# A change to a kernel

A Trainium2 kernel in raw Bass. Each change is traced through the code before it is run; then its result is given, and at the end why.

## The inputs

From the reference program:

~~~python
kernel_name = 'mk_flamingo_gated_d1_seqx_r4_e969a6'
~~~

The reference program's inputs, by name, type and shape:

~~~text
x: float32 [4, 512, 256]
ctx_1024: float32 [4, 512, 256]
g_xattn: float32 [1]
g_ffn: float32 [1]
L0_xattn_igate_w: float32 [8, 768]
L0_xattn_igate_b: float32 [8]
L0_xattn_fgate_w: float32 [8, 768]
L0_xattn_fgate_b: float32 [8]
L0_xattn_ln_scale: float32 [256]
L0_ffn_gate_w: float32 [8, 256]
L0_ffn_lb_bias: float32 [8]
L0_ffn_w1: float32 [8, 256, 256]
L0_ffn_w2: float32 [8, 256, 256]
L0_ffn_cfc: float32 [256, 256]
L0_ffn_cproj: float32 [256, 256]
~~~

## The kernel

This version passes the check below. Parts that the changes do not touch are left out, as marked.

~~~python
from contextlib import ExitStack
import numpy as np
import concourse.bass as bass
from concourse import mybir
F32 = mybir.dt.float32
I32 = mybir.dt.int32
U32 = mybir.dt.uint32
BF16 = mybir.dt.bfloat16
ALU = mybir.AluOpType
ACT = mybir.ActivationFunctionType
AX = mybir.AxisListType
P = 128
B, S, D = 4, 512, 256
NH, DH = 8, 32
C = S // P
KC = D // P
NBH = B * NH
HG = NH // 4
DV = DH + 1
GV = 4 * DV
E = 8
# ... lines 22 to 26 left out
UNIT = 256
HALF = UNIT // P
BLOCKS = T // UNIT + 1
REGION = BLOCKS * UNIT
NU = (2 * T + E * (UNIT - 1)) // UNIT
ROW = 2 * D
CHUNKS = B * C
SEG = CHUNKS * E
# ... lines 35 to 41 stand in the diff
LOWEST = -3.0e38
HIGHEST = 3.0e38
LEAST = -2.0 ** -126
def gated_block(nc, x, ctx, ctxT, experts, gate_w, gate_b, row, route_w, parts, xs, ys, out):
    es = ExitStack()
    with es:
        def sb(name, shape, dt=F32):
            return es.enter_context(nc.sbuf_tensor(name, shape, dt))
        def sem(name):
            return es.enter_context(nc.semaphore(name))
        x_all = sb("x_all", [P, B, C, D])
        qT2 = sb("qT2", [P, 2, B, KC, S], BF16)
# ... lines 54 to 70 left out
        def img(b):
            return img01[:, b] if b < 2 else (img2, img3)[b - 2]
        def row_words(b):
            return img(b).rearrange("p c d -> p (c d)").bitcast(F32).rearrange("p (c d) -> p c d", c=C)
# ... lines 75 to 89 left out
        neg_half = sb("neg_half", [P, C])
        eps_c = sb("eps_c", [P, C])
# ... lines 92 to 94 left out
        ln_gain = sb("ln_gain", [P, D])
# ... lines 96 to 113 left out
        q_tok = sb("q_tok", [P, 2, C, D])
        st2 = sb("st2", [P, 2, C, 6])
        mv2 = sb("mv2", [P, 2, C, 2])
# ... lines 117 to 123 stand in the diff
        state2 = sb("state2", [P, 2, HG, C - 1, GV], BF16)
        carried = sb("carried", [P, C, GV])
        h_sum = sb("h_sum", [P, C, NH, DV])
        norm = sb("norm", [P, 3, C, NH])
        h_n = sb("h_n", [P, C, D])
        zeros_c = h_n[:, 0].bitcast(BF16)
        lo_rows = p_sb[0:NBH, 0:2]
        xn_b = [q_tok[:, 0]] * 3 + [d_sb[:].rearrange("p a s -> p (a s)").rearrange("p (c d) -> p c d", c=C)]
# ... lines 132 to 161 left out
        slot = sb("slot", [P, B, 2, C], I32)
# ... lines 163 to 169 left out
        zeros_s = sb("zeros_s", [P, SEG])
        cum = sb("cum", [P, B, C, E])
# ... lines 172 to 180 left out
        unit_row_i = sb("unit_row_i", [P, NU], I32)
        unit_diag = sb("unit_diag", [NU, NU])
        slot_block_i = sb("slot_block_i", [P, 2 * CHUNKS], I32)
        slot_block = sb("slot_block", [P, 2 * CHUNKS])
# ... lines 185 to 198 stand in the diff
        LOGITS, PLACES, COUNTS, SUMS = 0, 64, 128, (C - 1) * GV
        bank = [es.enter_context(nc.psum_tensor(f"bank{i}", [P, 512], F32)) for i in range(8)]
        l_x = [sem(f"l_x{b}") for b in range(B)]
        l_kT = [sem(f"l_kT{b}") for b in range(B)]
        l_ctx = [sem(f"l_ctx{b}") for b in range(B)]
# ... lines 204 to 206 left out
        g_step = sem("g_step")
# ... lines 208 to 211 left out
        mv1_ok, var1_ok, rs1_ok, q_ok, qT_psum = (sem(n) for n in ("mv1_ok", "var1_ok", "rs1_ok", "q_ok", "qT_psum"))
# ... lines 213 to 216 left out
        ones_v_ok, zero_ok, sel_ok = sem("ones_v_ok"), sem("zero_ok"), sem("sel_ok")
        k_hi_ok, q_hi_ok, q_lo_ok, neg1_ok, decay_wide_ok, gate_lo_ok = (
            sem(n) for n in ("k_hi_ok", "q_hi_ok", "q_lo_ok", "neg1_ok", "decay_wide_ok", "gate_lo_ok"))
        k_lo_ok = [sem(f"k_lo_ok{b}") for b in range(B)]
        am_hi_ok, am_rest_ok, neg_m_ok = sem("am_hi_ok"), sem("am_rest_ok"), sem("neg_m_ok")
        l_pad = [sem(f"l_pad{h}") for h in range(HG)]
        state_hi_ok, state_lo_ok = sem("state_hi_ok"), sem("state_lo_ok")
        k_wt_ok, d_ok, exp_ok, qk_ok, p_ok, pv_ok = (
# ... lines 225 to 232 stand in the diff
        row_hi_ok, row_ok = sem("row_hi_ok"), sem("row_ok")
        centred_ok, logit_psum, logit_ok, probs_ok = (sem(n) for n in ("centred_ok", "logit_psum", "logit_ok", "probs_ok"))
        chosen_ok, pos_psum, pos_free, slot_ok = (sem(n) for n in ("chosen_ok", "pos_psum", "pos_free", "slot_ok"))
        route_const, table_ok = sem("route_const"), sem("table_ok")
# ... lines 237 to 240 left out
        sent = sem("sent")
        l_unit = [sem(f"l_unit{i}") for i in range(XB)]
        u_up, u_relu, u_sq_hi, u_sq, u_sq_lo, u_down, u_y = (
            sem(n) for n in ("u_up", "u_relu", "u_sq_hi", "u_sq", "u_sq_lo", "u_down", "u_y"))
        y_out = [sem(f"y_out{i}") for i in range(YB)]
# ... lines 246 to 252 stand in the diff
        def _(sp):
            def load_x(b):
                sp.dma_start(x_all[:, b], x[b].rearrange("(c p) d -> p c d", p=P)).then_inc(l_x[b], 16)
            def load_kT(b):
                sp.dma_start(kT_stage[:, b], ctxT[b].rearrange("(k p) s -> p k s", p=P)).then_inc(l_kT[b], 16)
            def load_expert(b, i):
                sp.dma_start(w_stage[:, i], experts[:, 3 * (b - 1) + i]).then_inc(l_w[i], 16)
            load_x(0)
            sp.dma_start(gate_raw[:], gate_w.rearrange("p j (g h) -> p j g h", g=2)).then_inc(l_gate, 16)
            sp.dma_start(consts[:], row.to_broadcast([P, D + E + 2])).then_inc(l_consts, 16)
# ... lines 263 to 268 left out
            for b in range(B):
                for c in range(C):
                    sp.dma_start(vaug[:, b, c, :, 0:DH], ctx[b, c * P:(c + 1) * P, :].rearrange("p (h d) -> p h d", h=NH))\
                        .then_inc(l_ctx[b], 16)
            for i in range(3):
                load_expert(1, i)
            def pad_group(b, hg):
# ... lines 276 to 282 stand in the diff
            pad_group(0, 1)
            def store_parts(b):
                sp.wait_ge(k_lo_ok[b], 1)
                for i, tile in enumerate((kT2, qT2)):
                    if i == 1:
                        sp.wait_ge(q_hi_ok, KC * (b + 1))
                        sp.wait_ge(q_lo_ok, KC * (b + 1))
                    sp.dma_start(parts[b - 1, i].rearrange("t p f -> p t f"), tile[:, :, b].rearrange("p t k s -> p t (k s)")).then_inc(parted, 16)
            for b in range(1, B):
                store_parts(b)
            def next_group(b, hg):
                sp.wait_ge(qk_ok, (b - 1) * NH + 4 * (hg + 1))
                for i, order in enumerate(((0, 0, 1), (0, 1, 0))):
                    for m, part in enumerate(order):
# ... lines 297 to 314 stand in the diff
                for c in range(C):
                    sp.dma_start_transpose(xT_part(b, slice(0, 2)).rearrange("p t k s -> p (t k) s")[:, :, c * P:(c + 1) * P],
                                           img(b)[:, c, :]).then_inc(turned[b], 16)
            turn_rows(0)
            turn_rows(1)
            sp.wait_ge(qk_ok, B * NH)
            turn_rows(2)
            turn_rows(3)
            def store(t):
                sp.wait_ge(y_ok, t + 1)
                sp.dma_start(out[t // C, t % C * P:(t % C + 1) * P], x_all[:, t // C, t % C]).then_inc(stored, 16)
            def first_row_of(u):
# ... lines 327 to 334 stand in the diff
                sp.dma_start_transpose(xu[:, u % XB].rearrange("p t k s -> p (t k) s"),
                                       xs.bitcast(BF16)[bass.ds(row0[u], UNIT), :]).then_inc(l_unit[u % XB], 16)
# ... lines 337 to 340 left out
            sp.wait_ge(stored, 16 * CHUNKS)
        @block.gpsimd
        def _(gp):
# ... lines 344 to 346 left out
            g.affine_select(out=ident[:], in_=ident[:], compare_op=ALU.not_equal, fill=1.0, base=0,
                            pattern=[[-1, P]], channel_multiplier=1).then_inc(ident_ok, 1)
# ... lines 349 to 352 left out
            def rsqrt(mv, rs, nb, var_ok, neg_ok, n, done):
                g.tensor_tensor(mv[:, :, 1], mv[:, :, 1], eps_c[:], ALU.add)
                g.tensor_tensor(mv[:, :, 0], mv[:, :, 0], minus1[:], ALU.mult).then_inc(var_ok, 1)
                gp.wait_ge(var_ok, n)
                g.tensor_tensor(rs, mv[:, :, 1], neg_half[:], ALU.pow).then_inc(neg_ok, 1)
                gp.wait_ge(neg_ok, n)
                g.tensor_tensor(nb, mv[:, :, 0], rs, ALU.mult).then_inc(done, 1)
# ... lines 360 to 373 left out
            for b in range(B):
                for gate in range(2):
                    at = gate * NBH + b * NH
# ... lines 377 to 381 left out
            def k_low(b):
                gp.wait_ge(k_hi_ok, 1)
                g.tensor_tensor(kT2[:, 1, b].rearrange("p k s -> p (k s)"), kT_stage[:, b].rearrange("p k s -> p (k s)"),
                                kT2[:, 0, b].rearrange("p k s -> p (k s)"), ALU.subtract).then_inc(k_lo_ok[b], 1)
# ... lines 386 to 391 stand in the diff
            gp.wait_ge(g_step, 8)
            for q in range(3):
                g.affine_select(out=pick3[:], in_=pick3[:], compare_op=ALU.not_equal, fill=1.0,
                                base=-NBH * q, pattern=[[-1, NBH]], channel_multiplier=1).then_inc(g_step, 1)
                gp.wait_ge(g_step, 9 + q)
            g.memset(ones_row[:], 1.0).then_inc(ones_ok, 1)
            g.affine_select(out=mask[:], in_=zeros_c.rearrange("p (c s) -> p c s", c=C),
                            compare_op=ALU.is_ge, fill=NEG, base=0,
                            pattern=[[0, C], [1, P]], channel_multiplier=-1).then_inc(const_ok, 1)
# ... lines 401 to 404 left out
            g.tensor_tensor(am_rest[:, 0], am[:, 0], am3[0:32, 0], ALU.subtract).then_inc(am_rest_ok, 1)
            gp.wait_ge(neg_m_ok, 1)
            g.tensor_tensor(rows[0:32].rearrange("p (c s) -> p c s", c=C),
                            am[:, 0].rearrange("p (c s) -> p c s", c=C),
# ... lines 409 to 425 stand in the diff
                    gp.wait_ge(xn_ok, t)
# ... lines 427 to 443 stand in the diff
                g.tensor_tensor(w_lo[:, e].rearrange("p a k d -> p (a k d)"),
                                w_stage[:, i].rearrange("p a k d -> p (a k d)"),
                                w_hi[:, e].rearrange("p a k d -> p (a k d)"), ALU.subtract).then_inc(w_ok, 1)
            gp.wait_ge(ex_ok, 1)
            gp.wait_ge(l_ctx[0], 16 * C)
# ... lines 449 to 461 stand in the diff
                            pattern=[[1, E], [-1, E]], channel_multiplier=0)
# ... lines 463 to 523 stand in the diff
                    gp.wait_ge(y_out[i], 16 * len(range(i, DONE[t], YB)))
                if t >= GB:
                    gp.wait_ge(y_ok, t - GB + 1)
                for k in range(2):
                    g.indirect_dma_start(
                        out=y_tok[:, t % GB, k, :], out_offset=None, in_=ys[0:DONE[t] * UNIT],
                        in_offset=bass.IndirectOffsetOnAxis(ap=slot_y[:, t // C, k, t % C:t % C + 1].bitcast(U32), axis=0))\
                        .then_inc(gathered[t % GB], 16)
        @block.tensor
        def _(pe):
            mm = nc.tensor.matmul
# ... lines 535 to 597 left out
            def head_values(b, j):
# ... lines 599 to 602 left out
                for c in range(C):
                    at = (c % 2) * UNIT + (j % 4) * DV
# ... lines 605 to 607 left out
            def group_state(b, hg):
                if hg == 0:
                    pe.wait_ge(k_wt_ok, b + 1)
                if isinstance(b, int) and b + hg == 0:
                    pe.wait_ge(decay_ok, 1)
                    pe.wait_ge(ones_v_ok, 1)
                    pe.wait_ge(l_ctx[0], 16 * C)
                    pe.wait_ge(l_bias, 32)
                    for k in range(KC):
                        mm(bank[7][:, SUMS:SUMS + E], vaug[:, 0, 0, 0, DH:DV].to_broadcast([P, P]), route[:, k, :],
                           start=(k == 0), stop=(k == KC - 1))
                if b + hg > 0:
# ... lines 620 to 626 stand in the diff
                pe.wait_ge(state_lo_ok, b * HG + hg + 1)
                if not isinstance(b, int) or b + hg > 0:
                    pe.wait_ge(comb_ok, b * HG + hg)
# ... lines 630 to 642 left out
            def router(b):
                pe.wait_ge(xT_f_ok, KC * (b + 1))
                for c in range(C):
                    for k in range(KC):
                        last = mm(bank[6 if b == 2 else 7][:, LOGITS + c * E:LOGITS + (c + 1) * E], xT_b[b][:, k, c * P:(c + 1) * P], route_c[:, k, :],
                                  start=(k == 0), stop=(k == KC - 1))
                last.then_inc(logit_psum, 1)
            def places(b):
                to = bank[6 if b == 2 else 7]
                pe.wait_ge(chosen_ok, b + 1)
                flat = chosen[:].rearrange("p c e -> p (c e)")
                mm(to[:, PLACES:PLACES + C * E], ltri[:], flat, start=True, stop=False)
                for c in range(C - 1):
                    n = C - 1 - c
                    mm(to[:, PLACES + (c + 1) * E:PLACES + C * E].rearrange("p (c e) -> p c e", c=n), ones_b[:],
                       chosen[:, c:c + 1, :].to_broadcast([P, n, E]), start=False, stop=(c == C - 2))
                for c in range(C):
                    n = C - c
                    last = mm(to[:, COUNTS + c * E:COUNTS + C * E].rearrange("p (c e) -> p c e", c=n), ones_b[:],
                              chosen[:, c:c + 1, :].to_broadcast([P, n, E]), start=(c == 0), stop=(c == C - 1))
                last.then_inc(pos_psum, 1)
# ... lines 664 to 692 stand in the diff
            pe.wait_ge(a_ok, 1)
            keep_busy(bank[1], 10)
# ... lines 695 to 731 left out
            def down(b):
                pe.wait_ge(hi_ok, KC * (b + 1))
                pe.wait_ge(lo_ok, KC * (b + 1))
                for c in range(C):
                    for h in range(KC):
                        for m, (s, w) in enumerate(((sq_hi, w_hi), (sq_hi, w_lo), (sq_lo, w_hi))):
                            at = (c % 2) * D
# ... lines 739 to 753 left out
            def unit_down(u, e):
# ... lines 755 to 758 left out
                for j in range(HALF):
                    for h in range(KC):
                        for m, (s, w) in enumerate(((unit_hi, w_hi), (unit_hi, w_lo), (unit_lo, w_hi))):
                            last = mm(bank[4 + u % 2][:, j * D:(j + 1) * D],
                                      s[:, u % HB, h, j * P:(j + 1) * P], w[:, e, 1, h, :],
                                      start=(h == 0 and m == 0), stop=(h == KC - 1 and m == MIXED - 1))
# ... lines 765 to 771 stand in the diff
            pe.wait_ge(pos_free, 2)
            router(2)
            up(1)
            places(2)
            transpose_x(3, (2, 3))
            pe.wait_ge(pos_free, 2)
# ... lines 778 to 806 left out
        def _(act):
# ... lines 808 to 811 left out
            def normalise(to, data, rs, nb, done, chunks=range(C)):
                for c in chunks:
                    last = s.activation(to[:, c, :], data[:, c, :], ACT.Identity, bias=nb[:, c:c + 1], scale=rs[:, c:c + 1])
                if done is not None:
                    last.then_inc(done, 1)
# ... lines 817 to 863 left out
            def high_part(b, i):
                e = 3 * (b - 1) + i
                act.wait_ge(l_w[i], 16 * b)
                s.activation(w_hi[:, e].rearrange("p a k d -> p (a k d)"),
                             w_stage[:, i].rearrange("p a k d -> p (a k d)"), ACT.Copy).then_inc(w_hi_ok, 1)
            def state_blocks(b, hg):
# ... lines 870 to 880 left out
                last.then_inc(masked_ok, 1)
            def state_high(b, hg):
                n = b * HG + hg
                act.wait_ge(state_ok, n + 1)
# ... lines 885 to 894 stand in the diff
                    if 0 < t < 3:
                        act.wait_ge(row_ok, t)
                    if t == 3:
                        act.wait_ge(p_ok, B * NH)
                normalise(xn_b[t], x_all[:, t], rs2[:, 1], nb2[:, 1], xn_ok if half else None, (2 * half, 2 * half + 1))
            def row_high(b):
                act.wait_ge(xn_ok, b + 1)
                if b == 2:
                    act.wait_ge(qk_ok, B * NH)
# ... lines 904 to 906 left out
            def copy_x(b, frm):
                for k in range(KC):
                    act.wait_ge(xT_psum, KC * b + k + 1)
                    if 0 < b < 3:
                        act.wait_ge(logit_psum, b)
                    if b == 3:
                        act.wait_ge(pv_ok, B * NH)
                    s.activation(xT_b[b][:, k, :], bank[frm[k]][:], ACT.Copy).then_inc(xT_f_ok, 1)
            def probabilities():
                act.wait_ge(logit_ok, B)
                s.activation(probs[:].rearrange("p b c e -> p (b c e)"), logits[:].rearrange("p b c e -> p (b c e)"),
                             ACT.Exp, scale=-1.0).then_inc(probs_ok, 1)
            def batch(b):
                for j in range(NH):
                    head_exp(b, j)
                    if j % 4 == 0:
# ... lines 923 to 939 stand in the diff
            def relu(b):
                if b == 0:
                    act.wait_ge(pv_ok, B * NH)
# ... lines 943 to 960 left out
            def first_root(i, n, mv_ok, t):
                act.wait_ge(mv_ok, t + 1)
                s.activation(root[:, n - 1, 0], mv2[:, i, :, 1], ACT.Ln, bias=eps_c[:, 0:1]).then_inc(ln_ok, 1)
                act.wait_ge(ln_ok, n)
# ... lines 965 to 973 stand in the diff
            relu(0)
# ... lines 975 to 981 stand in the diff
            relu(1)
            square(1)
# ... lines 984 to 1019 left out
        def _(dve):
            v = nc.vector
            steps = [0]
            def step(ins):
                steps[0] += 1
                ins.then_inc(v_step, 1)
                dve.wait_ge(v_step, steps[0])
# ... lines 1027 to 1146 left out
            def norm_divide(t):
                if t > 0:
                    dve.wait_ge(x1_ok, 2 * t)
                step(v.reciprocal(norm[:, 2], norm[:, 1]))
                v.tensor_tensor(h_n[:].rearrange("p c (h d) -> p (c h) d", h=NH),
# ... lines 1152 to 1160 stand in the diff
                for c in range(C):
                    last = v.bn_aggr(mv2[:, 0, c, :], st2[:, 0, c, :])
                last.then_inc(mvA_ok, 1)
            def statsB(t, half):
                dve.wait_ge(x1_ok, 2 * (t + 1))
                for c in (2 * half, 2 * half + 1):
                    last = v.bn_stats(st2[:, 1, c, :], x_all[:, t, c, :])
                last.then_inc(stB_ok, 1)
            def meanB(t):
                if t > 0:
                    dve.wait_ge(xn_ok, t)
                for c in range(C):
                    last = v.bn_aggr(mv2[:, 1, c, :], st2[:, 1, c, :])
                last.then_inc(mvB_ok, 1)
            def row_low(b):
                dve.wait_ge(row_hi_ok, b + 1)
                v.tensor_tensor(img(b)[:, :, D:2 * D], xn_b[b][:], img(b)[:, :, 0:D], ALU.subtract).then_inc(row_ok, 1)
            def read_logits(b):
                dve.wait_ge(logit_psum, b + 1)
                dve.wait_ge(rsB_ok, b + 1)
                raw = bank[6 if b == 2 else 7][:, LOGITS:LOGITS + C * E].rearrange("p (c e) -> p c e", c=C)
                v.tensor_tensor(logits[:, b], raw, rs2[:, 1].unsqueeze(2).to_broadcast([P, C, E]), ALU.mult).then_inc(logit_ok, 1)
            def choose(b):
# ... lines 1184 to 1196 left out
            def place(b):
                at = bank[6 if b == 2 else 7]
                base = first_row[:] if b == 0 else cum[:, b - 1, C - 1, :]
                base = base.unsqueeze(1).to_broadcast([P, C, E])
                if b == 0:
                    dve.wait_ge(route_const, 1)
                dve.wait_ge(pos_psum, b + 1)
                step(v.tensor_tensor(pos[:], at[:, PLACES:PLACES + C * E].rearrange("p (c e) -> p c e", c=C), base, ALU.add))
                v.tensor_tensor(cum[:, b], at[:, COUNTS:COUNTS + C * E].rearrange("p (c e) -> p c e", c=C), base, ALU.add)\
                    .then_inc(pos_free, 1)
# ... lines 1207 to 1218 stand in the diff
                for b in range(B):
                    step(v.scalar_tensor_tensor(picked[:], probs[:, b].unsqueeze(1).to_broadcast([P, 2, C, E]), HIGHEST,
                                                onehot[:, b], ALU.min, ALU.mult))
                    step(v.tensor_reduce(prob_k[:, :, b], picked[:], AX.X, ALU.add))
# ... lines 1223 to 1259 left out
            def return_rows():
                flat = slot[:].rearrange("p b k c -> p (b k c)")
                step(v.tensor_tensor(same_block[:], same_block[:], unit_row[:].unsqueeze(1).to_broadcast([P, 2 * CHUNKS, NU]), ALU.mult))
                step(v.tensor_reduce(slot_unit[:], same_block[:], AX.X, ALU.add))
# ... lines 1264 to 1329 stand in the diff
                dve.wait_ge(root_ok, n)
# ... lines 1331 to 1337 stand in the diff
                dve.wait_ge(stB_ok, 2 * (t + 1))
                meanB(t)
# ... lines 1340 to 1347 left out
            def accumulate(b):
                dve.wait_ge(down_ok, b + 1)
                for c in range(C):
                    at = (c % 2) * D
# ... lines 1352 to 1359 left out
            def unit_low(u):
# ... lines 1361 to 1364 left out
                v.tensor_tensor(unit_lo[:, u % HB].rearrange("p h s -> p (h s)"), unit_sq[:, u % 2],
                                unit_hi[:, u % HB].rearrange("p h s -> p (h s)"), ALU.subtract).then_inc(u_sq_lo, 1)
            def combine(t):
                b, c = t // C, t % C
                dve.wait_ge(gathered[t % GB], 32 * (t // GB + 1))
                step(v.scalar_tensor_tensor(x_all[:, b, c], y_tok[:, t % GB, 0], weight[:, 0, b, c:c + 1], x_all[:, b, c],
                                            ALU.mult, ALU.add))
# ... lines 1372 to 1405 stand in the diff
            accumulate(0)
            accumulate(1)
# ... lines 1408 to 1427 left out
def kernel(x, ctx_1024, g_xattn, g_ffn, L0_xattn_igate_w, L0_xattn_igate_b, L0_xattn_fgate_w, L0_xattn_fgate_b,
# ... lines 1429 to 1432 left out
    def halves(w):
# ... lines 1434 to 1451 left out
    xs = nc.dram_tensor("xs", (E * REGION + UNIT, D), F32).ap()
# ... lines 1453 to 1457 left out
~~~

## The check

Each version is built for the chip and then run in the instruction-level simulator with its race detector on. The run must end, and the outputs must be finite and agree with the reference within bounds. A version can fail by a data race, a semaphore race, a deadlock, NaN or inf, wrong values, a read of memory that it has not written, or a refusal by the build. The simulator fills memory that was never written with NaN and refuses most reads of bytes that still belong to an earlier tile.

## Change 1, to the kernel above

~~~diff
--- before.py
+++ after.py
@@ -35,7 +35,8 @@
 XB, YB, HB, GB = 4, 6, 4, 8
 DONE = [(2 * P * (t + 1) - E) // UNIT + E for t in range(CHUNKS)]
 ADD_LAG, EARLY = 15, 8
-RUN = UNIT * E // P
+CLEAR = 4 * P
+CLEARS = E * REGION // CLEAR
 LN_EPS, EPS, W_EPS = 1e-5, 1e-6, 1e-6
 SCALE = float(DH) ** -0.5
 NEG = -1e30
@@ -117,7 +118,7 @@
         rs2 = sb("rs2", [P, 2, C])
         nb2 = sb("nb2", [P, 2, C])
         minus1 = sb("minus1", [P, C])
-        k_wt = sb("k_wt", [P, C - 1, D])
+        k_wt = sb("k_wt", [P, 2, C - 1, D])
         heads = sb("heads", [P, 2 + PS, S])
         d_sb, p_sb = heads[:, 0:2], heads[:, 2:]
         state = sb("state", [P, HG, C - 1, GV])
@@ -185,14 +186,7 @@
         slot_unit = sb("slot_unit", [P, 2 * CHUNKS])
         slot_y = sb("slot_y", [P, B, 2, C], I32)
         same_block = h_sum[:].rearrange("p c h d -> p (c h d)")[:, 0:2 * CHUNKS * NU].rearrange("p (i u) -> p i u", u=NU)
-        fill_sel = sb("fill_sel", [P, E])
-        fill_step = sb("fill_step", [P, 1])
-        fill_step_i = sb("fill_step_i", [P, 1], I32)
-        run_row = sb("run_row", [P, E])
-        run_row_i = sb("run_row_i", [P, E], I32)
-        fill_at = sb("fill_at", [P, E])
-        fill_sum = sb("fill_sum", [P, 1])
-        fill_row = sb("fill_row", [P, 1], I32)
+        blank = sb("blank", [P, D])
         row_tab = sb("row_tab", [P, 1], I32)
         expert_tab = sb("expert_tab", [P, 1], I32)
         shared_banks = ((0, 1), (4, 5), (2, 3), (6, 7))
@@ -225,8 +219,8 @@
             sem(n) for n in ("k_wt_ok", "d_ok", "exp_ok", "qk_ok", "p_ok", "pv_ok"))
         local_ok, masked_ok, carry_ok, state_ok, inter_ok, scaled_ok, comb_ok = (
             sem(n) for n in ("local_ok", "masked_ok", "carry_ok", "state_ok", "inter_ok", "scaled_ok", "comb_ok"))
-        hn_ok, stA_ok, mvA_ok, rsA_ok, hl_ok, gained_ok, x1_ok = (
-            sem(n) for n in ("hn_ok", "stA_ok", "mvA_ok", "rsA_ok", "hl_ok", "gained_ok", "x1_ok"))
+        hn_ok, stA_ok, mvA_ok, rsA_ok, x1_ok = (
+            sem(n) for n in ("hn_ok", "stA_ok", "mvA_ok", "rsA_ok", "x1_ok"))
         stB_ok, mvB_ok, rsB_ok, xn_ok = (sem(n) for n in ("stB_ok", "mvB_ok", "rsB_ok", "xn_ok"))
         w_hi_ok, w_ok = sem("w_hi_ok"), sem("w_ok")
         xT_psum, xT_f_ok = sem("xT_psum"), sem("xT_f_ok")
@@ -246,7 +240,7 @@
         gathered = [sem(f"gathered{i}") for i in range(GB)]
         y_ok = sem("y_ok")
         parted = sem("parted")
-        cleared, fill_row_ok = sem("cleared"), sem("fill_row_ok")
+        cleared = sem("cleared")
         blocks_psum, slot_y_ok = sem("blocks_psum"), sem("slot_y_ok")
         block = es.enter_context(nc.Block())
         @block.sync
@@ -276,7 +270,7 @@
                 for h in range(4):
                     r = h * DH
                     sp.dma_start(q_pad[r:r + DH, :, hg * 4 + h, :], qT2[r:r + DH, :, b, hg, :]).then_inc(l_pad[hg], 16)
-            sp.wait_ge(zero_ok, 2)
+            sp.wait_ge(zero_ok, 3)
             sp.wait_ge(q_hi_ok, KC)
             sp.wait_ge(q_lo_ok, KC)
             pad_group(0, 0)
@@ -297,18 +291,26 @@
                         sp.dma_start(stack[m * DH:(m + 1) * DH, i, hg * 4:hg * 4 + 4, :],
                                      parts[b - 1, i, part, :, hg * S:(hg + 1) * S].rearrange("(h d) s -> d h s", h=4))\
                             .then_inc(l_pad[hg], 16)
+            def clear(chunks):
+                for i in chunks:
+                    sp.dma_start(xs[i * CLEAR:(i + 1) * CLEAR].rearrange("(p j) d -> p j d", p=P),
+                                 blank[:].unsqueeze(1).to_broadcast([P, CLEAR // P, D])).then_inc(cleared, 16)
+            def next_expert(b, i):
+                if b + 1 < B:
+                    sp.wait_ge(w_ok, 3 * (b - 1) + i + 1)
+                    load_expert(b + 1, i)
+            sp.dma_start(xs[E * REGION:].rearrange("(p j) d -> p j d", p=P),
+                         blank[:].unsqueeze(1).to_broadcast([P, UNIT // P, D])).then_inc(cleared, 16)
+            clear(range(0, 10))
             sp.wait_ge(parted, 16 * 2 * (B - 1))
-            sp.wait_ge(route_const, 1)
-            sp.dma_start(xs[E * REGION:].rearrange("(p j) (h d) -> p (j h) d", p=P, h=2), zeros_s[:].unsqueeze(1).to_broadcast([P, 4, SEG]))\
-                .then_inc(cleared, 16)
             for b in range(1, B):
                 next_group(b, 0)
-                for i in range(3):
-                    if i == 2:
-                        next_group(b, 1)
-                    if b + 1 < B:
-                        sp.wait_ge(w_ok, 3 * (b - 1) + i + 1)
-                        load_expert(b + 1, i)
+                next_expert(b, 0)
+                next_expert(b, 1)
+                clear(((), range(10, 18), range(24, 28), range(32, CLEARS))[b])
+                next_group(b, 1)
+                next_expert(b, 2)
+                clear(((), range(18, 24), range(28, 32), ())[b])
             def turn_rows(b):
                 sp.wait_ge(row_hi_ok, b + 1)
                 sp.wait_ge(row_ok, b + 1)
@@ -327,8 +329,7 @@
                 return sp.value_load(row_tab[u:u + 1, 0:1], min_val=0, max_val=E * REGION)
             sp.wait_ge(table_ok, 1)
             row0 = [first_row_of(u) for u in range(EARLY)]
-            sp.wait_ge(cleared, 16)
-            sp.wait_ge(sent, 16 * (2 * C * B + 1))
+            sp.wait_ge(sent, 16 * 2 * C * B)
             for u in range(NU):
                 if u >= XB:
                     sp.wait_ge(u_up, u - XB + 1)
@@ -386,6 +387,7 @@
             rsqrt_x(2)
             k_low(1)
             rsqrt_x(3)
+            g.memset(blank[:], 0.0).then_inc(zero_ok, 1)
             g.memset(q_pad[:, 1].rearrange("p h s -> p (h s)").bitcast(F32), 0.0).then_inc(zero_ok, 1)
             g.memset(zeros_c, 0.0).then_inc(g_step, 1)
             g.memset(pick3[:], 0.0).then_inc(g_step, 1)
@@ -409,17 +411,19 @@
                             am[:, 1].rearrange("p (c s) -> p c s", c=C)[:, :, P - 1:P].to_broadcast([NBH, C, P]),
                             ALU.add).then_inc(state_row_ok, 1)
             def weigh_keys(b):
-                if not isinstance(b, int) or b > 0:
-                    gp.wait_ge(local_ok, b * HG)
-                g.tensor_tensor(k_wt[:].rearrange("p c (h d) -> p c h d", h=NH),
+                if b >= 2:
+                    gp.wait_ge(local_ok, (b - 1) * HG)
+                g.tensor_tensor(k_wt[:, b % 2].rearrange("p c (h d) -> p c h d", h=NH),
                                 vaug[:, b, 0:C - 1, :, 0:DH],
                                 ex[:, 0:C - 1, bass.ds(b * NH, NH)].unsqueeze(3).to_broadcast([P, C - 1, NH, DH]),
                                 ALU.mult).then_inc(k_wt_ok, 1)
             norms = [B]
-            def attention_norm(t):
+            def attention_root(t):
                 norms[0] += 1
                 gp.wait_ge(mvA_ok, t + 1)
-                rsqrt(mv2[:, 0], rs2[:, 0], nb2[:, 0], var1_ok, neg1_ok, norms[0], rsA_ok)
+                g.tensor_tensor(mv2[:, 0, :, 1], mv2[:, 0, :, 1], eps_c[:], ALU.add).then_inc(var1_ok, 1)
+                gp.wait_ge(var1_ok, norms[0])
+                g.tensor_tensor(rs2[:, 0], mv2[:, 0, :, 1], neg_half[:], ALU.pow).then_inc(rsA_ok, 1)
             def expert_norm(t):
                 norms[0] += 1
                 if t > 0:
@@ -427,17 +431,20 @@
                     gp.wait_ge(chosen_ok, t)
                 gp.wait_ge(mvB_ok, t + 1)
                 rsqrt(mv2[:, 1], rs2[:, 1], nb2[:, 1], var1_ok, neg1_ok, norms[0], rsB_ok)
-            def add_residual(t):
-                for half in range(2):
-                    n = 2 * t + half + 1
-                    at = slice(2 * half, 2 * half + 2)
-                    gp.wait_ge(hl_ok, n)
-                    g.tensor_tensor(h_n[:, at], h_n[:, at], ln_gain[:].unsqueeze(1).to_broadcast([P, 2, D]),
-                                    ALU.mult).then_inc(gained_ok, 1)
-                    gp.wait_ge(gained_ok, n)
-                    g.tensor_tensor(x_all[:, t, at].rearrange("p c d -> p (c d)"),
-                                    x_all[:, t, at].rearrange("p c d -> p (c d)"),
-                                    h_n[:, at].rearrange("p c d -> p (c d)"), ALU.add).then_inc(x1_ok, 1)
+            def row_low(b):
+                gp.wait_ge(row_hi_ok, b + 1)
+                g.tensor_tensor(img(b)[:, :, D:2 * D], xn_b[b][:], img(b)[:, :, 0:D], ALU.subtract).then_inc(row_ok, 1)
+            def send(b, k, c):
+                g.indirect_dma_start(
+                    out=xs, out_offset=bass.IndirectOffsetOnAxis(ap=slot[:, b, k, c:c + 1].bitcast(U32), axis=0),
+                    in_=row_words(b)[:, c, :], in_offset=None).then_inc(sent, 16)
+            def send_rows(b, k):
+                if k == 0:
+                    gp.wait_ge(slot_ok, b + 1)
+                    gp.wait_ge(row_hi_ok, b + 1)
+                    gp.wait_ge(row_ok, b + 1)
+                for c in range(C):
+                    send(b, k, c)
             def low_part(b, i):
                 e = 3 * (b - 1) + i
                 gp.wait_ge(w_hi_ok, e + 1)
@@ -449,13 +456,7 @@
             weigh_keys(0)
             g.memset(ones_b[:], 1.0).then_inc(g_step, 1)
             g.memset(least[:], LEAST).then_inc(g_step, 1)
-            g.memset(fill_sel[:], 1.0).then_inc(g_step, 1)
-            gp.wait_ge(g_step, 14)
-            g.affine_select(out=fill_sel[:], in_=fill_sel[:], compare_op=ALU.is_ge, fill=0.0, base=0,
-                            pattern=[[-P // E, E]], channel_multiplier=1).then_inc(g_step, 1)
-            gp.wait_ge(g_step, 15)
-            g.affine_select(out=fill_sel[:], in_=fill_sel[:], compare_op=ALU.is_ge, fill=0.0, base=P // E - 1,
-                            pattern=[[P // E, E]], channel_multiplier=-1)
+            gp.wait_ge(g_step, 13)
             g.affine_select(out=ltri[:], in_=ones_b[:], compare_op=ALU.is_gt, fill=0.0, base=0,
                             pattern=[[1, P]], channel_multiplier=-1)
             g.affine_select(out=least[:], in_=least[:], compare_op=ALU.is_gt, fill=0.0, base=0,
@@ -463,61 +464,48 @@
             g.iota(first_row_i[:], [[REGION, E]], base=0, channel_multiplier=0)
             g.iota(first_block_i[:], [[BLOCKS, E]], base=0, channel_multiplier=0)
             g.iota(unit_no_i[:], [[0, 1]], base=0, channel_multiplier=1)
-            g.iota(fill_step_i[:], [[0, 1]], base=0, channel_multiplier=RUN)
-            g.iota(run_row_i[:], [[UNIT, E]], base=0, channel_multiplier=0)
             g.iota(unit_row_i[:], [[1, NU]], base=0, channel_multiplier=0)
             g.memset(n_units[:, 0], 0.0)
             g.memset(zeros_s[:], 0.0)
             g.memset(origin[:, SEG:SEG + 1], 2.0 * E * BLOCKS)
             g.memset(turn[:], 1.0).then_inc(g_step, 1)
-            gp.wait_ge(g_step, 16)
+            gp.wait_ge(g_step, 14)
             g.tensor_copy(first_row[:], first_row_i[:])
-            g.tensor_copy(fill_step[:], fill_step_i[:])
-            g.tensor_copy(run_row[:], run_row_i[:])
             g.tensor_copy(first_block[:], first_block_i[:])
             g.tensor_copy(unit_no[:], unit_no_i[:])
             g.tensor_copy(unit_row[:], unit_row_i[:])
             g.memset(turn[:].rearrange("p (t e) -> p t e", e=E)[:, :, E - 1:E], 1.0 - E).then_inc(g_step, 1)
-            gp.wait_ge(g_step, 17)
+            gp.wait_ge(g_step, 15)
             g.memset(turn[:, SEG - 1:SEG], 0.0).then_inc(route_const, 1)
             gp.wait_ge(gain_ok, 1)
             gp.wait_ge(am3_ok, 1)
             gp.wait_ge(mid_ok, 1)
             low_part(1, 0)
+            gp.wait_ge(l_ctx[1], 16 * C)
+            weigh_keys(1)
             low_part(1, 1)
             low_part(1, 2)
-            gp.wait_ge(l_ctx[1], 16 * C)
-            weigh_keys(1)
-            for b in range(1, B):
-                if b + 1 < B:
-                    low_part(b + 1, 0)
+            for b in range(1, B - 1):
                 if b >= 2:
                     expert_norm(b - 2)
-                if b + 1 < B:
-                    low_part(b + 1, 1)
-                attention_norm(b - 1)
-                if b + 1 < B:
-                    low_part(b + 1, 2)
-                    gp.wait_ge(l_ctx[b + 1], 16 * C)
-                    weigh_keys(b + 1)
-                if b < 3:
-                    add_residual(b - 1)
-            def send(b, k, c):
-                g.indirect_dma_start(
-                    out=xs, out_offset=bass.IndirectOffsetOnAxis(ap=slot[:, b, k, c:c + 1].bitcast(U32), axis=0),
-                    in_=row_words(b)[:, c, :], in_offset=None).then_inc(sent, 16)
-            for b in range(B):
-                if b == B - 1:
-                    gp.wait_ge(fill_row_ok, 1)
-                    g.indirect_dma_start(
-                        out=xs, out_offset=bass.IndirectOffsetOnAxis(ap=fill_row[:].bitcast(U32), axis=0),
-                        in_=qT2[:].rearrange("p t b k s -> p (t b k s)").bitcast(F32), in_offset=None).then_inc(sent, 16)
-                gp.wait_ge(slot_ok, b + 1)
-                gp.wait_ge(row_hi_ok, b + 1)
-                gp.wait_ge(row_ok, b + 1)
-                for k in range(2):
-                    for c in range(C):
-                        send(b, k, c)
+                gp.wait_ge(l_ctx[b + 1], 16 * C)
+                weigh_keys(b + 1)
+                low_part(b + 1, 0)
+                attention_root(b - 1)
+                if b >= 2:
+                    row_low(b - 2)
+                low_part(b + 1, 1)
+                low_part(b + 1, 2)
+            expert_norm(1)
+            gp.wait_ge(cleared, 16 * (CLEARS + 1))
+            send_rows(0, 0)
+            attention_root(2)
+            row_low(1)
+            send_rows(0, 1)
+            expert_norm(2)
+            for b in range(1, B):
+                send_rows(b, 0)
+                send_rows(b, 1)
             gp.wait_ge(slot_y_ok, 1)
             for t in range(CHUNKS):
                 for i in range(YB):
@@ -620,7 +608,7 @@
                     pe.wait_ge(centred_ok, 1)
                     pe.wait_ge(masked_ok, b * HG + hg)
                 for c in range(C - 1):
-                    last = mm(bank[7][:, c * GV:(c + 1) * GV], k_wt[:, c, hg * P:(hg + 1) * P],
+                    last = mm(bank[7][:, c * GV:(c + 1) * GV], k_wt[:, b % 2, c, hg * P:(hg + 1) * P],
                               vaug[:, b, c, hg * 4:hg * 4 + 4, :].rearrange("p h d -> p (h d)"), start=True, stop=True)
                 last.then_inc(local_ok, 1)
             def group_inter(b, hg):
@@ -664,29 +652,27 @@
             def batch(b, first):
                 for j in range(NH):
                     head_scores(b, j)
+                    if b >= 2 and j == 3:
+                        pe.wait_ge(centred_ok, 1)
+                        router(b - 2)
                     if j % 4 == 0:
                         if b == 3 and j == 0:
-                            pe.wait_ge(logit_ok, 1)
-                        if b == 3 and j == 4:
                             pe.wait_ge(pos_free, 1)
+                        if b >= 2 and j == 4:
+                            pe.wait_ge(logit_ok, b - 1)
                         group_state(b, j // 4)
                     if j >= LAG:
                         head_values(b, j - LAG)
                     elif not first:
                         head_values(b - 1, NH + j - LAG)
-                    if b >= 2 and j == 6:
-                        pe.wait_ge(masked_ok, HG * b + 2)
-                        pe.wait_ge(comb_ok, HG * b + 1)
-                        if b == 3:
-                            pe.wait_ge(pos_free, 1)
+                    if b >= 2 and j == 1:
+                        pe.wait_ge(masked_ok, HG * b + 1)
+                        pe.wait_ge(scaled_ok, HG * b)
                         transpose_x(b - 2, (7, 6))
                     if b >= 2 and j == 7:
-                        pe.wait_ge(centred_ok, 1)
-                        router(b - 2)
-                    if b == 3 and j == 2:
                         pe.wait_ge(route_const, 1)
-                        pe.wait_ge(masked_ok, HG * b + 1)
-                        places(0)
+                        pe.wait_ge(masked_ok, HG * b + 2)
+                        places(b - 2)
                     if j % 4 == 3:
                         group_inter(b, j // 4)
             pe.wait_ge(const_ok, 3)
@@ -765,7 +751,6 @@
                 last.then_inc(u_down, 1)
             head_values(B - 1, NH - 2)
             head_values(B - 1, NH - 1)
-            places(1)
             pe.wait_ge(p_ok, B * NH)
             transpose_x(2, (2, 3))
             up(0)
@@ -885,10 +870,6 @@
                 if not isinstance(b, int) or b > 0:
                     act.wait_ge(inter_ok, n - 1)
                 s.activation(state2[:, 0, hg], state[:, hg], ACT.Copy).then_inc(state_hi_ok, 1)
-            def normaliseA(t, half):
-                if half == 0:
-                    act.wait_ge(rsA_ok, t + 1)
-                normalise(h_n[:], h_n[:], rs2[:, 0], nb2[:, 0], hl_ok, (2 * half, 2 * half + 1))
             def normaliseB(t, half):
                 if half == 0:
                     act.wait_ge(rsB_ok, t + 1)
@@ -923,17 +904,15 @@
                         state_blocks(b, j // 4)
                     if j % 4 == 1:
                         state_high(b, j // 4)
-                    if b + 1 < B and j in (0, 2, 4):
-                        high_part(b + 1, j // 2)
-                    if b >= 1 and j in (6, 7):
-                        normaliseA(b - 1, j - 6)
+                    if b + 1 < B and j in (0, 6, 7):
+                        high_part(b + 1, (0, 6, 7).index(j))
                     if b >= 2:
-                        if j in (3, 4):
-                            normaliseB(b - 2, j - 3)
+                        if j == 1:
+                            copy_x(b - 2, (7, 6))
+                        if j in (2, 3):
+                            normaliseB(b - 2, j - 2)
                         if j == 5:
                             row_high(b - 2)
-                        if j == 6:
-                            copy_x(b - 2, (7, 6))
             act.wait_ge(const_ok, 3)
             for b in range(B):
                 batch(b)
@@ -965,9 +944,6 @@
                 s.activation(root[:, n - 1, 0], root[:, n - 1, 0], ACT.Exp, scale=-0.5).then_inc(root_ok, 1)
             copy_x(2, (2, 3))
             first_root(0, 1, mvA_ok, B - 1)
-            first_root(1, 2, mvB_ok, B - 2)
-            normaliseA(B - 1, 0)
-            normaliseA(B - 1, 1)
             normaliseB(2, 0)
             normaliseB(2, 1)
             row_high(2)
@@ -975,7 +951,7 @@
             square(0)
             square_high(0)
             copy_x(3, (2, 3))
-            first_root(1, 3, mvB_ok, B - 1)
+            first_root(1, 2, mvB_ok, B - 1)
             normaliseB(3, 0)
             normaliseB(3, 1)
             row_high(3)
@@ -1152,9 +1128,9 @@
                                 h_sum[:, :, :, 0:DH].rearrange("p c h d -> p (c h) d"),
                                 norm[:, 2].rearrange("p c h -> p (c h)").unsqueeze(2).to_broadcast([P, C * NH, DH]),
                                 ALU.mult).then_inc(hn_ok, 1)
-            def statsA(t, half):
+            def statsA(t):
                 dve.wait_ge(hn_ok, t + 1)
-                for c in (2 * half, 2 * half + 1):
+                for c in range(C):
                     last = v.bn_stats(st2[:, 0, c, :], h_n[:, c, :])
                 last.then_inc(stA_ok, 1)
             def meanA(t):
@@ -1207,12 +1183,6 @@
                 step(v.tensor_tensor(picked[:], onehot[:, b], pos[:].unsqueeze(1).to_broadcast([P, 2, C, E]), ALU.mult))
                 step(v.tensor_reduce(pos[:, 0:2, 0:C], picked[:], AX.X, ALU.add))
                 v.tensor_copy(slot[:, b], pos[:, 0:2, 0:C]).then_inc(slot_ok, 1)
-            def fill_rows():
-                dve.wait_ge(pos_free, B)
-                step(v.tensor_tensor(fill_at[:], cum[:, B - 1, C - 1, :], run_row[:], ALU.subtract))
-                step(v.tensor_tensor(fill_at[:], fill_at[:], fill_sel[:], ALU.mult))
-                step(v.tensor_reduce(fill_sum[:], fill_at[:], AX.X, ALU.add))
-                v.tensor_tensor(fill_row[:], fill_sum[:], fill_step[:], ALU.add).then_inc(fill_row_ok, 1)
             def pick():
                 dve.wait_ge(probs_ok, 1)
                 dve.wait_ge(slot_ok, B)
@@ -1264,66 +1234,66 @@
                 step(v.tensor_tensor(slot_unit[:], slot_unit[:], slot_block[:], ALU.subtract))
                 v.scalar_tensor_tensor(slot_y[:].rearrange("p b k c -> p (b k c)"), slot_unit[:], float(UNIT), flat,
                                        ALU.mult, ALU.add).then_inc(slot_y_ok, 1)
-            def residual(t, halves=(0, 1)):
-                for half in halves:
-                    at = slice(2 * half, 2 * half + 2)
-                    dve.wait_ge(hl_ok, 2 * t + half + 1)
-                    step(v.tensor_tensor(h_n[:, at], h_n[:, at], ln_gain[:].unsqueeze(1).to_broadcast([P, 2, D]), ALU.mult))
-                    v.tensor_tensor(x_all[:, t, at].rearrange("p c d -> p (c d)"),
-                                    x_all[:, t, at].rearrange("p c d -> p (c d)"),
-                                    h_n[:, at].rearrange("p c d -> p (c d)"), ALU.add).then_inc(x1_ok, 1)
+            def gained_rows(t):
+                for c in range(C):
+                    last = v.scalar_tensor_tensor(h_n[:, c], h_n[:, c], mv2[:, 0, c, 0:1], ln_gain[:], ALU.subtract, ALU.mult)
+                step(last)
+            def residual(t):
+                if t < B - 1:
+                    dve.wait_ge(rsA_ok, t + 1)
+                for c in range(C):
+                    last = v.scalar_tensor_tensor(x_all[:, t, c], h_n[:, c], rs2[:, 0, c:c + 1], x_all[:, t, c], ALU.mult, ALU.add)
+                    if c % 2 == 1:
+                        last.then_inc(x1_ok, 1)
             def batch(b):
                 for j in range(NH):
                     head_product(b, j)
                     if j == 0:
                         if b == 0:
                             centre_route()
+                        if b == 3:
+                            place(0)
                         if b >= 1:
                             group_scale(b - 1, 1)
                         group_states(b, 0)
-                        if b >= 2:
-                            statsB(b - 2, 0)
                     if j == 1 and b >= 1:
                         group_add(b - 1, 1)
                         norm_sum(b - 1)
-                        if b >= 2:
-                            statsB(b - 2, 1)
                     if j == 2:
                         state_low(b, 0)
-                        if b >= 2:
-                            dve.wait_ge(stB_ok, 2 * (b - 1))
-                            meanB(b - 2)
                         if b >= 1:
                             norm_divide(b - 1)
-                    if j == 3:
-                        if b == 3:
-                            place(0)
-                        if b >= 1:
-                            statsA(b - 1, 0)
+                    if j == 3 and b >= 1:
+                        statsA(b - 1)
+                        dve.wait_ge(stA_ok, b)
+                        meanA(b - 1)
+                        if b >= 2:
+                            read_logits(b - 2)
                     if j == 4:
                         group_scale(b, 0)
                         group_states(b, 1)
                         if b >= 1:
-                            statsA(b - 1, 1)
+                            gained_rows(b - 1)
                     if j == 5:
                         group_add(b, 0)
                         if b >= 1:
-                            dve.wait_ge(stA_ok, 2 * b)
-                            meanA(b - 1)
+                            residual(b - 1)
                     if j == 6:
                         state_low(b, 1)
                         if b >= 2:
-                            row_low(b - 2)
-                    if b == 2 and j == 7:
-                        read_logits(0)
-                        choose(0)
+                            choose(b - 2)
+                    if j == 7 and b >= 1:
+                        statsB(b - 1, 0)
+                        statsB(b - 1, 1)
+                        dve.wait_ge(stB_ok, 2 * b)
+                        meanB(b - 1)
             step(v.memset(carried[:, 0], 0.0))
             dve.wait_ge(decay_ok, 1)
             dve.wait_ge(const_ok, 3)
             dve.wait_ge(ex_ok, 1)
             for b in range(B):
                 batch(b)
-            def inverse_root(i, n, mv_ok, t, done):
+            def inverse_root(i, n, mv_ok, t):
                 at = root[:, n - 1]
                 dve.wait_ge(mv_ok, t + 1)
                 step(v.tensor_scalar(at[:, 1], mv2[:, i, :, 1], LN_EPS, None, ALU.add))
@@ -1331,7 +1301,6 @@
                 step(v.tensor_tensor(at[:, 2], at[:, 0], at[:, 0], ALU.mult))
                 step(v.scalar_tensor_tensor(at[:, 2], at[:, 2], -0.5, at[:, 1], ALU.mult, ALU.mult))
                 step(v.scalar_tensor_tensor(rs2[:, i], at[:, 2], 1.5, at[:, 0], ALU.add, ALU.mult))
-                v.scalar_tensor_tensor(nb2[:, i], mv2[:, i, :, 0], -1.0, rs2[:, i], ALU.mult, ALU.mult).then_inc(done, 1)
             def norm_rows(t):
                 statsB(t, 0)
                 statsB(t, 1)
@@ -1372,34 +1341,28 @@
                 v.scalar_tensor_tensor(x_all[:, b, c], y_tok[:, t % GB, 1], weight[:, 1, b, c:c + 1], x_all[:, b, c],
                                        ALU.mult, ALU.add).then_inc(y_ok, 1)
             group_scale(B - 1, 1)
-            residual(2)
-            read_logits(1)
-            choose(1)
+            place(1)
             group_add(B - 1, 1)
             norm_sum(B - 1)
-            place(1)
             norm_divide(B - 1)
-            statsA(B - 1, 0)
-            statsA(B - 1, 1)
-            dve.wait_ge(stA_ok, 2 * B)
+            statsA(B - 1)
+            dve.wait_ge(stA_ok, B)
             meanA(B - 1)
-            norm_rows(2)
-            inverse_root(0, 1, mvA_ok, B - 1, rsA_ok)
-            inverse_root(1, 2, mvB_ok, B - 2, rsB_ok)
+            gained_rows(B - 1)
             read_logits(2)
             choose(2)
-            residual(B - 1, (0,))
+            inverse_root(0, 1, mvA_ok, B - 1)
+            residual(B - 1)
+            norm_rows(B - 1)
+            row_low(2)
             place(2)
-            row_low(2)
-            residual(B - 1, (1,))
-            norm_rows(B - 1)
-            inverse_root(1, 3, mvB_ok, B - 1, rsB_ok)
+            inverse_root(1, 2, mvB_ok, B - 1)
+            v.scalar_tensor_tensor(nb2[:, 1], mv2[:, 1, :, 0], -1.0, rs2[:, 1], ALU.mult, ALU.mult).then_inc(rsB_ok, 1)
             square_low(0)
             read_logits(3)
             choose(3)
             row_low(3)
             place(3)
-            fill_rows()
             square_low(1)
             tables()
             square_low(2)
~~~

### Trace

1. Hunks in order.
- Constants: `RUN` goes; `CLEAR = 512`, `CLEARS = E * REGION // CLEAR`. With T taken as B·S = 2048 (its line is left out): BLOCKS 9, REGION 2304, CLEARS 36.
- `k_wt` gets two slots. The `fill_*` and `run_row*` tiles go; `blank` [P, D] is new.
- Semaphores `hl_ok`, `gained_ok`, `fill_row_ok` go.
- Sync: `zero_ok` wait 2→3; `xs` cleared by 37 DMAs from `blank` on `cleared`; the `cleared` wait goes; `sent` wait becomes 512.
- GpSimd: `blank` memset; `weigh_keys` on slot b%2; `attention_root`, `row_low`, `send_rows`; `g_step` renumbered; tail reordered.
- Tensor: `k_wt[:, b % 2]`; `transpose_x` to j=1, `router` j=3, `places` j=7, all on bank 7 (and 6).
- Scalar: `normaliseA` goes; `high_part` at j 0, 6, 7; `copy_x` j=1; `normaliseB` j 2, 3; one `first_root` goes.
- Vector: whole `statsA`; `gained_rows`, `residual` new; batch and tail reordered; the `nb2` write leaves `inverse_root`.

2. `blank` and the clears. The memset adds a third `zero_ok` increment, and `sp.wait_ge(zero_ok, 3)` precedes every clear on the sync queue. Ranges 0–10, 10–18, 18–24, 24–28, 28–32, 32–36 give 36 chunks; the tail makes 37. The destinations are disjoint, and the repeated source is allowed. `gp.wait_ge(cleared, 16 * (CLEARS + 1))` = 592 is the full count and precedes the first `send_rows`. The unit loads wait on `sent` 512 = 32 sends, also full, so the clears are ordered before them. Does the `cleared` wait deadlock? The last clear, at b=3, follows `next_group(3, 0)`, which needs `qk_ok` ≥ 20; Tensor reaches that in batch 2 j=3, needing only `expert_norm(0)` and earlier GpSimd work. No cycle.

3. `g_step`. After `pick3` it stands at 11; `ones_b` 12, `least` 13, wait 13; `turn` 14, wait 14; strided memset 15, wait 15. Consistent.

4. `k_wt`. `weigh_keys(2)` waits `local_ok` ≥ 2, both groups of batch 0, the readers of slot 0. `weigh_keys(3)` waits 4, covering slot 1. Readers wait `k_wt_ok` ≥ b+1. Growth is 3 KiB plus 1 KiB of `blank`; the SBUF total cannot be formed from the printed lines.

5. `var1_ok`, `neg1_ok`, `norms`. The counter starts at `norms = [B]` = 4. In the passing code every step went through `rsqrt`, which raises `var_ok` once and `neg_ok` once and waits both at the same `n`. So both stand at 4 after the four `rsqrt_x` calls (their body is left out; a different start for `neg1_ok` would have broken the equal waits of the passing code). New GpSimd order:
- b=1: `attention_root(0)`: n=5, `var1_ok` 5; no `neg1_ok` increment, it stays 4.
- b=2: `expert_norm(0)`: n=6, `var1_ok` 6, the pow raises `neg1_ok` to 5, `gp.wait_ge(neg_ok, n)` wants 6.
- `attention_root(1)` n=7; `expert_norm(1)` n=8 with `neg1_ok` 6; `attention_root(2)` n=9; `expert_norm(2)` n=10 with 7.

Is there another increment of `neg1_ok`? The diff adds none, and the only printed source is `then_inc(neg_ok, 1)` in `rsqrt`, on the GpSimd queue itself, behind the wait. The final value would be 7 even without the stall. The count follows to the failure: GpSimd stops in `expert_norm(0)` at `neg1_ok` = 5 against 6. `rsB_ok` never reaches 1, so `normaliseB(0, 0)` on Scalar and `read_logits(0)` on Vector stop, and Tensor stops at `logit_ok` 1 in batch 2 j=4. This holds on every schedule.

6. Work that runs before or beside that stall, checked for an earlier fault. `expert_norm(0)` needs `mvB_ok` 1, given by `meanB(0)` in batch 1 j=7.
- Batch 1 j=2: `norm_divide(0)` writes `h_n`, raises `hn_ok`. j=3: `statsA(0)` waits `hn_ok` 1; wait `stA_ok` 1; `meanA(0)` raises `mvA_ok`.
- j=4: `gained_rows(0)` reads `mv2[:, 0, c, 0:1]`, written by `bn_aggr` in `meanA(0)` with no wait on `mvA_ok`. The Trainium skill, "VectorE: DVE Perf Modes", says a same-engine read-after-write is stale without a semaphore or an intervening op. Between them stand `head_product(1, 4)`, `group_scale(1, 0)` and `group_states(1, 1)`; whether they hold a `step` is in lines left out. The order is probable but not shown.
- `gained_rows` writes `h_n`, read by `bn_stats`, closed by the `stA_ok` wait. GpSimd writes `mv2[:, 0, :, 1]`, the variance column; Vector reads column 0, disjoint bytes.
- j=5: `residual(0)` waits `rsA_ok` 1; `step(last)` covers `h_n`. `attention_root(0)` sits behind `weigh_keys(2)` (`local_ok` 2, early) and `low_part(2, 0)` (`high_part(2, 0)` at batch 1 j=0). It arrives. `x1_ok` gains 2, matching `statsB` at `2 * (t + 1)`.
- Operands: all SBUF, fp32, partition 0 starts; one pointer scalar each. Legal.

7. Banks 7 and 6 in batch 2. `group_state(2, 0)` at j=0 overwrites bank 7 columns 0–395 after `masked_ok` 4. `transpose_x(0, (7, 6))` at j=1 waits `masked_ok` 5, so Scalar has read that state, and `scaled_ok` 4 for bank 6. Is `x_all[:, 0]` final? The wait inside `transpose_x` is left out. `copy_x(0)` waits `xT_psum`; `router(0)` at j=3 waits `xT_f_ok` 2 before writing LOGITS. `centre_route` in batch 0 precedes all of it through `centred_ok`. These close as far as printed.

8. Places beyond the stall, briefly.
- `group_state(b, 1)` waits `logit_ok` b−1 before overwriting the logits; `group_state(3, 0)` waits `pos_free` 1 from `place(0)`.
- `expert_norm(1)` waits `xn_ok` ≥ 1 and `chosen_ok` ≥ 1, so `read_logits(0)` has used `rs2[:, 1]`.
- Tail: `first_root` n=1, 2 match `inverse_root` n=1, 2; `residual(3)` follows the last `step` on `rs2[:, 0]`. `rsB_ok` would total 3+1 = 4. `row_ok` gets two from GpSimd and two from Vector; `row_low(2)` needs `row_high(2)`, behind `act.wait_ge(row_ok, 2)` in `normaliseB(2, 0)`, which keeps the order.
- The removed fill scatter and `fill_rows` take `fill_row_ok` and one `sent` count with them; both are adjusted.

9. Weighing. The mismatch in step 5 is certain on every schedule: `attention_root` advances `norms` without raising `neg1_ok`, and the first `expert_norm` waits for 6 with 5 reachable. The `mv2` read in step 6 would come earlier but is only possible, resting on unseen lines. The forecast is a hang at `gp.wait_ge(neg_ok, n)` in `expert_norm(0)`.

Verdict before the run: it deadlocks (chance of passing: 3 in 100).

### Result

The version deadlocked.

~~~text
DeadlockException: Deadlock detected!
simulate(): machine quiescent with 8 timeline(s) still parked — deadlock:
  Core 0: PL waits for an instruction of its own.
  Core 0: PL is stuck at I-742 (TensorTensor, kernel.py:360): neg1_ok (Sem155) is 5 and must be >= 6. PL I-764 (TensorTensor, kernel.py:358) would add 1, but comes 12 instructions after this wait, on the same engine; 1 more instruction would add to it.
  Core 0: DVE is stuck at I-5160 (EventSemaphore, just before kernel.py:1084): exp_ok (Sem171) is 19 and must be >= 20. ACT I-4422 (Activation, kernel.py:848) would add 1, but comes 3 instructions after I-4418, where ACT is stuck; 12 more instructions would add to it.
  Core 0: PE is stuck at I-1731 (EventSemaphore, just before kernel.py:611): logit_ok (Sem199) is 0 and must be >= 1. DVE I-5174 (TensorTensor, kernel.py:1158) would add 1, but comes 11 instructions after I-5160, where DVE is stuck; 3 more instructions would add to it.
  Core 0: ACT is stuck at I-4418 (Activation, kernel.py:799): rsB_ok (Sem189) is 0 and must be >= 1. PL I-742 (TensorTensor, kernel.py:360) would add 1, but PL is stuck at it; 3 more instructions would add to it.
  Core 0: SP is stuck at I-195 (DMACopy, kernel.py:291): qk_ok (Sem172) is 21 and must be >= 24. PE I-1751 (Matmult, kernel.py:579) would add 1, but comes 17 instructions after I-1731, where PE is stuck; 10 more instructions would add to it.
~~~

## Trying a fix

Step 5 found it: `attention_root` advances `norms` without raising `neg1_ok`, hence 5 against 6. It needs its own count, `varA_ok`; `expert_norm` then keeps matching counts. Step 6's unordered `mv2` read is bare in Vector's tail, where `gained_rows(B - 1)` directly follows `meanA(B - 1)`; a `mvA_ok` wait closes it.

~~~diff
--- before.py
+++ after.py
@@ -220,6 +220,6 @@
         local_ok, masked_ok, carry_ok, state_ok, inter_ok, scaled_ok, comb_ok = (
             sem(n) for n in ("local_ok", "masked_ok", "carry_ok", "state_ok", "inter_ok", "scaled_ok", "comb_ok"))
-        hn_ok, stA_ok, mvA_ok, rsA_ok, x1_ok = (
-            sem(n) for n in ("hn_ok", "stA_ok", "mvA_ok", "rsA_ok", "x1_ok"))
+        hn_ok, stA_ok, mvA_ok, varA_ok, rsA_ok, x1_ok = (
+            sem(n) for n in ("hn_ok", "stA_ok", "mvA_ok", "varA_ok", "rsA_ok", "x1_ok"))
         stB_ok, mvB_ok, rsB_ok, xn_ok = (sem(n) for n in ("stB_ok", "mvB_ok", "rsB_ok", "xn_ok"))
         w_hi_ok, w_ok = sem("w_hi_ok"), sem("w_ok")
@@ -420,8 +420,7 @@
             norms = [B]
             def attention_root(t):
-                norms[0] += 1
                 gp.wait_ge(mvA_ok, t + 1)
-                g.tensor_tensor(mv2[:, 0, :, 1], mv2[:, 0, :, 1], eps_c[:], ALU.add).then_inc(var1_ok, 1)
-                gp.wait_ge(var1_ok, norms[0])
+                g.tensor_tensor(mv2[:, 0, :, 1], mv2[:, 0, :, 1], eps_c[:], ALU.add).then_inc(varA_ok, 1)
+                gp.wait_ge(varA_ok, t + 1)
                 g.tensor_tensor(rs2[:, 0], mv2[:, 0, :, 1], neg_half[:], ALU.pow).then_inc(rsA_ok, 1)
             def expert_norm(t):
@@ -1236,4 +1235,5 @@
                                        ALU.mult, ALU.add).then_inc(slot_y_ok, 1)
             def gained_rows(t):
+                dve.wait_ge(mvA_ok, t + 1)
                 for c in range(C):
                     last = v.scalar_tensor_tensor(h_n[:, c], h_n[:, c], mv2[:, 0, c, 0:1], ln_gain[:], ALU.subtract, ALU.mult)
~~~

`attention_root` waits for 1, 2, 3 on `varA_ok`; the three `expert_norm` calls want 5, 6, 7 on both `var1_ok` and `neg1_ok`, all supplied. The new Vector wait follows its own increment, so it cannot block. One semaphore comes in where the change removed three. The risk is a fault behind the stall: reordered bank 7 uses, or waits in left-out bodies such as `choose`. The printed tail closes, so a pass is more likely than not. Chance of passing: 72 in 100.

The patched version passed the check.

The pass confirms separate counts for `attention_root` and `expert_norm`; the patched version was not run on a chip. The patch cures the deadlock and gives up no part of the change. The `mvA_ok` wait in `gained_rows` was never tested alone, so the run does not prove it necessary. It orders a read that, in the tail, directly follows its write. Keeping `var1_ok` with a second Python counter for `neg1_ok` would also mend the stall.

## Why change 1 failed

The rule comes from the code: `rsqrt` raises `var_ok` and `neg_ok` once each and waits on both at the same `n`, so `norms` must count only calls that raise both. In the kernel before the change, `attention_norm` went through `rsqrt`, which kept them level.

A chip would hang too (not run): the wait cannot be met on any schedule, a cause that the Trainium skill, "Debugging Trainium Hangs", names first.

The trace in hindsight. Step 5 decided it. One clause there is false: "`read_logits(0)` on Vector stop". Vector stops 11 instructions before its `logit_ok` increment, at `exp_ok` 19 against 20 (16 + 3 exps issued before ACT stalls).

Step 2 lists `expert_norm(0)` among what Tensor needs to reach `qk_ok` 20. It is not needed: the message shows `qk_ok` at 21 with `expert_norm(0)` unfinished, and SP already past the last clear, waiting for 24 in `next_group(3, 1)`. The start value 4 rested on the left-out `rsqrt_x`; the message confirms it. T = 2048 in steps 1 and 2 was a guess, and steps 6 and 7 rested on left-out lines.

Step 6's `mv2` read drew no report in batch 1. The trace did not examine this read in the tail, where `gained_rows(B - 1)` directly follows `meanA(B - 1)`, and the failing run never reached it; the patched version waits on `mvA_ok` there.

To carry over. When a call to a helper is replaced by a shorter inline sequence that still advances a shared Python counter, list every semaphore waited at that counter and recount each one's increments up to the next remaining call.
